# A change to a kernel

A Trainium2 kernel in raw Bass for eight cores. Each change is traced through the code before it is run; then its result is given, and at the end why.

## The inputs

From the reference program:

~~~python
kernel_name = 'mk_hybrid_d1_jaxref_1024_02ed6e'
~~~

The reference program's inputs, by name, type and shape, before any split over the cores:

~~~text
L0_attn_a_x: float32 [16, 2048, 1024]
L0_attn_a_Wq: float32 [1024, 1024]
L0_attn_a_bq: float32 [1024]
L0_attn_a_Wk: float32 [1024, 1024]
L0_attn_a_bk: float32 [1024]
L0_attn_a_Wv: float32 [1024, 1024]
L0_attn_a_bv: float32 [1024]
L0_attn_a_Wo: float32 [1024, 1024]
L0_attn_b_Wq: float32 [1024, 1024]
L0_attn_b_Wk: float32 [1024, 1024]
L0_attn_b_Wv: float32 [1024, 1024]
L0_attn_b_Wo: float32 [1024, 1024]
L0_attn_b_bo: float32 [1024]
L0_ffn_Wp1: float32 [1024, 128]
L0_ffn_bp1: float32 [128]
L0_ffn_Wp2: float32 [128, 8]
L0_ffn_bp2: float32 [8]
L0_ffn_W1: float32 [8, 1024, 2048]
L0_ffn_b1: float32 [8, 2048]
L0_ffn_W2: float32 [8, 2048, 1024]
L0_ffn_b2: float32 [8, 1024]
L0_ffn_Wo: float32 [1024, 1024]
L0_ffn_bo: float32 [1024]
~~~

## The kernel

This version passes the check below. Parts that the changes do not touch are left out, as marked.

~~~python
import numpy as np
from contextlib import ExitStack
import concourse.bass as bass
import concourse.mybir as mybir
from concourse.bass_utils import run_bass_kernel_spmd
from concourse.bass_core_rust import IndirectOffsetOnAxis
F32 = mybir.dt.float32
BF16 = mybir.dt.bfloat16
I32 = mybir.dt.int32
ALU = mybir.AluOpType
AX = mybir.AxisListType
AF = mybir.ActivationFunctionType
B, S, D = 16, 2048, 1024
H, HD = 16, 64
NSEQ = 2
NT = S // 128
NG = S // 512
NCH = D // 128
# ... lines 19 to 25 left out
TWO_PI_HI = float(np.float32(2 * np.pi))
TWO_PI_LO = float(2 * np.pi - np.float64(np.float32(2 * np.pi)))
KB = 1024
SEMS = (
    "const",
    "frq",
    "tab",
    "sin",
    "ld0", "ld1", "ld2", "ld3", "ld4", "ld5", "ld6", "ld7",
    "sd0", "sd1", "sd2", "sd3",
    "lns",
    "lnr",
    "lna",
    "lnv",
    "ldp",
    "bos",
    "tr",
    "tra",
    "trd",
    "wk0", "wk1", "wv0", "wv1", "wq0", "wq1", "wo0", "wo1", "bk", "bq", "bv", "bo",
    "kmm",
# ... lines 47 to 52 stand in the diff
    "vmm",
# ... lines 54 to 62 stand in the diff
    "om",
    "res",
    "xl",
    "rl0", "rl1", "rl2", "rl3", "bo3",
    "rpe",
    "rac",
    "rdv",
    "rpl",
    "g10", "g11", "g12", "g13", "g14", "g15", "g16", "g17",
    "g20", "g21", "g22", "g23", "g24", "g25", "g26", "g27",
    "gb1", "gb2",
    "hm",
    "hev",
    "rm",
    "rev",
    "prep",
    "padd",
    "bq_",
    "bk_",
    "bv_",
    "qsm",
# ... lines 84 to 98 left out
class Table:
    def __init__(self):
        self.at = {}
# ... lines 102 to 106 left out
    def N(self, sem, key=None, by=1):
        self.n[sem] = self.n.get(sem, 0) + by
        if key is not None:
            self.at[sem, key] = self.n[sem]
        return by
    def V(self, sem, key):
        return self.at[sem, key] if self.known else self.at.get((sem, key), 1)
    def last(self, sem):
        return self.n[sem]
def emit(nc, T):
    N, V, last = T.N, T.V, T.last
    es = ExitStack()
    xin = nc.dram_tensor("xin", [NSEQ, S, D], F32, kind="ExternalInput")
    yout = nc.dram_tensor("yout", [NSEQ, S, D], F32, kind="ExternalOutput")
    xs = nc.dram_tensor("xs", [NSEQ, S, D], F32, kind="Internal")
    wks = nc.dram_tensor("wks", [128, NCH, D], BF16, kind="Internal")
# ... lines 123 to 132 left out
    ]:
        dr[name] = nc.dram_tensor(name, shape, F32, kind="ExternalInput")
    sm = {name: es.enter_context(nc.semaphore(name)) for name in SEMS}
    place = [16512]
    def sb(name, shape, dt=F32):
        n = 4 if dt in (F32, I32) else 2
        for k in shape[1:]:
            n *= k
        t = nc.alloc_sbuf_tensor_at(name, shape, dt, offset=place[0])
        place[0] += (n + 31) // 32 * 32
        assert place[0] <= nc.sbuf_usable_end, name
        return t
    ident = sb("ident", [128, 128], BF16)
    psw = sb("psw", [128, 128], BF16)
# ... lines 147 to 165 left out
    w_q = put(16, "a_wq", [128, NCH, D], BF16)
    w_o = put(32, "a_wo", [128, NCH, D], BF16)
    k_sb = put(48, "k_sb", [128, NCH, S], BF16)
    w_k = put(80, "a_wk", [128, NCH, D], BF16)
    v_sb = put(80, "v_sb", [128, NT, NCH, 192], BF16)
    ring5 = [put(128 + 8 * i, f"ring5_{i}", [128, NCH, 512], BF16) for i in range(5)]
    cos_t = put(168, "cos_t", [128, S], BF16)
    sin_t = put(172, "sin_t", [128, S], BF16)
    e_sb = put(176, "e_sb", [128, 4, 1024], BF16)
    a_xe = put(176, "a_xe", [128, 2, D])
    pv_x = put(184, "pv_x", [128, 2, 512])
    pv_s = put(188, "pv_s", [128, 512])
    bv_bc = put(188, "bv_bc", [128, D], BF16)
    raw = put(190, "raw", [128, 2, 512], BF16)
    rt1 = put(192, "rt1", [128, 2, 512], BF16)
    rt2 = put(194, "rt2", [128, 2, 512], BF16)
    a_xt = put(196, "a_xt", [128, 2, D])
    a_xn = put(204, "a_xn", [128, D], BF16)
    bq_c = put(206, "bq_c", [128, NCH])
    bk_c = sb("bk_c", [128, NCH])
    x_buf = [a_xt[:, 0, :], a_xt[:, 1, :], a_xe[:, 0, :], a_xe[:, 1, :]]
    pos = put(48, "t_pos", [128, 512])
    ang = sb("t_ang", [128, 512])
    tq = sb("t_tq", [128, 512])
    tqi = sb("t_tqi", [128, 512], I32)
    tg1 = sb("t_g1", [128, 512])
# ... lines 192 to 198 stand in the diff
    class Layer:
        pass
    def layer(n, w1, w2, wo, h, xnT, rs, bo, xn, xt, more):
        f = Layer()
        f.w1 = [put(w1[i], f"w1s{n}{i}", [128, NCH, FF], BF16) for i in range(2)]
        f.w2 = [[put(o[i], f"w2s{n}{s}{i}", [128, 8, D], BF16) for i in range(2)]
                for s, o in enumerate((w2, (w1[0], w1[0] + 16)))]
        f.wo = put(wo, f"wof{n}", [128, NCH, D], BF16)
        f.h = put(h, f"h_sb{n}", [128, NFC, 512], BF16)
        f.xnT = [put(xnT[i], f"f_xnT{n}{i}", [128, NCH, 512], BF16) for i in range(2)]
        f.rs = put(rs, f"rs_sb{n}", [128, NCH, 512], BF16)
        f.bo = put(bo, f"bo_bc{n}", [128, D])
        f.xn = put(xn, f"f_xn{n}", [128, 2, D], BF16)
        f.xt = put(xt, f"f_xt{n}", [128, 8, D])
        f.r1 = put(more, f"r1_{n}", [128, 4])
        return f
    F_ = {1: layer(1, (0, 64), (136, 48), 32, 96, (152, 112), 120, 128, 132, 160, 192),
          3: layer(3, (0, 64), (32, 48), 96, 128, (120, 112), 144, 152, 156, 160, 192)}
    def router_place(tag, off, off_w):
        r = Layer()
        r.wp1 = put(off_w, f"wp1_{tag}", [128, NCH, NAV])
# ... lines 220 to 233 left out
        r.base = sb(f"sbase_{tag}", [128, 3])
# ... lines 235 to 266 left out
    bank = [es.enter_context(nc.psum_tensor(f"bank{i}", [128, 512], F32)) for i in range(4, 8)]
    half = [wide[0][:, 0, :], wide[0][:, 1, :], wide[1][:, 0, :], wide[1][:, 1, :]] + [b[:] for b in bank]
# ... lines 269 to 278 left out
        if ci < 24 and ci % (2 + s) == 2 * s:
            return 8 * s + (4 + ci // 2, (ci - 2) // 3)[s]
        return None
    def stats_at(s, ci):
        t0 = 4 if s == 0 else 8
        tt = flip_at(s, ci)
        return ([t0, t0 + 1] if ci == 0 else []) + ([tt + 2] if tt is not None and tt + 2 < NT else [])
    def ln_buf(s, t):
        return t % 4 if s == 0 else 1 if t < 8 else 1 + t % 2
    def o_buf(s, t):
        return 0 if t < 12 else ((0, 2, 3, 0), (0, 1, 2, 3))[s][t - 12]
    def ln_sem(s, t):
        return "lnv" if s == 1 and t < 8 else "lna"
    def pool_init(g):
        g.memset(ident[:], 0.0).then_inc(sm["const"], N("const"))
        g.memset(psw[:], 0.0).then_inc(sm["const"], N("const"))
        g.memset(mask2[:], 1.0).then_inc(sm["const"], N("const"))
        g.memset(sels[:], 0.0).then_inc(sm["const"], N("const"))
        g.wait_ge(sm["const"], last("const"))
        g.affine_select(out=ident[:], in_=ident[:], compare_op=ALU.not_equal,
# ... lines 299 to 313 stand in the diff
        g.memset(lnk[:], float(-np.log(SCALE_B)))
        g.iota(pos[:], pattern=[[1, 512]], base=0, channel_multiplier=0, allow_small_or_imprecise_dtypes=True)
        g.iota(rev8[:], pattern=[[-1, NEXP]], base=NEXP, channel_multiplier=0,
               allow_small_or_imprecise_dtypes=True)
        ins = g.iota(grid[:], pattern=[[128, NFC]], base=0, channel_multiplier=1,
               allow_small_or_imprecise_dtypes=True)
        ins.then_inc(sm["const"], N("const"))
        for b in range(NG):
            g.wait_ge(sm["const"], last("const"))
            g.memset(poff[32 * b:32 * b + 32, :], float(512 * b)).then_inc(sm["const"], N("const"))
        g.wait_ge(sm["const"], last("const"))
        f3 = frow[:].rearrange("p (b i) -> p b i", b=NG)
        for i in range(32):
            ins = g.memset(f3[:, :, i], float(np.float32(10000.0 ** (-i / 32.0))))
        ins.then_inc(sm["const"], N("const", "all"))
    def place(key):
        return 8 + key[1] if key[0] == 3 and key[1] < 4 else key[-1] % 8
    def pool_rstd(g, key):
        i = place(key)
        g.wait_ge(sm["lns"], V("lns", key))
        g.tensor_scalar(rn[:, i, 0:1], mv[:, i, 1:2], EPS_LN, None, ALU.add).then_inc(sm["lnr"], N("lnr"))
        g.wait_ge(sm["lnr"], last("lnr"))
        g.tensor_tensor(rn[:, i, 0:1], rn[:, i, 0:1], mhalf[:, 0:1], ALU.pow).then_inc(sm["lnr"], N("lnr"))
        g.wait_ge(sm["lnr"], last("lnr"))
        g.tensor_scalar(rn[:, i, 1:2], mv[:, i, 0:1], rn[:, i, 0:1], -1.0, ALU.mult, ALU.mult
                        ).then_inc(sm["lnr"], N("lnr", key))
    def load_w(g, n, nm, dst, src):
        for hf in range(2):
            g.dma_start(dst[:, hf * 4:hf * 4 + 4, :],
                        src.rearrange("(c p) j -> p c j", p=128)[:, hf * 4:hf * 4 + 4, :]
                        ).then_inc(sm[f"{nm}{hf}"], N(f"{nm}{hf}", n, 16))
    def pool_attn_a(g, n):
        load_w(g, n, "wk", w_k, dr["aWkT"])
        load_w(g, n, "wq", w_q, dr["aWqT"])
        load_w(g, n, "wv", w_v, dr["aWvT"])
        load_w(g, n, "wo", w_o, dr["aWoT"])
        for s in range(NSEQ):
            if s > 0:
                g.wait_ge(sm["nrm"], V("nrm", (s - 1, NG * NCH - 1)))
# ... lines 353 to 367 left out
            g.wait_ge(sm["pmm"], V("pmm", (s, "k", NG - 1, NCH - 1)))
            if s == 0:
                g.wait_ge(sm["wks"], V("wks", n))
            g.memset(v_sb[:, 0:6, :, 64:128], 1.0).then_inc(sm["ones"], N("ones", s))
# ... lines 372 to 375 left out
            for g_ in range(1, NG):
                for c in range(NCH):
                    pool_cos(g, "qev", (s, "q", g_, c), c, g_)
# ... lines 379 to 381 left out
            else:
                g.wait_ge(sm["qmm"], V("qmm", (s, "q", NG - 1, NCH - 1)))
# ... lines 384 to 387 left out
    def pool_cos(g, sem, key, c, g_):
        g.wait_ge(sm[sem], V(sem, key))
        prev = before_chunk(key, 2)
        if prev:
            g.wait_ge(sm["rope"], V("rope", prev))
        g.tensor_tensor(rt1[:, c % 2, :], raw[:, c % 2, :], cos_t[:, g_ * 512:(g_ + 1) * 512], ALU.mult
                        ).then_inc(sm["pt1"], N("pt1", key))
# ... lines 395 to 397 left out
    def before_chunk(key, by):
        i = CHUNKS.index(key) - by
        return CHUNKS[i] if i >= 0 else None
# ... lines 401 to 425 left out
    def pool_ffn(g, n):
        f = F_[n]
        if n == 1:
            g.wait_ge(sm["pv"], V("pv", (1, NG * NCH * NT - 1)))
            gather_w2(g, n, 0, range(8, NFC))
            g.wait_ge(sm["om"], V("om", (0, 1, NT - 1, 1)))
        g.wait_ge(sm["bo3"], V("bo3", n))
        load_w(g, n, "wo", f.wo, dr["fWo"])
        for G in range(2 * NG):
            if G == 1:
                pool_router_ones(g, n, 1)
            if G + 1 < 2 * NG:
                for tl in range(4):
                    pool_rstd(g, (n, (G + 1) * 4 + tl))
# ... lines 440 to 445 left out
            for tl in range(4):
                k = G * 4 + tl
# ... lines 448 to 463 left out
        if n == 1:
            g.wait_ge(sm["hm"], V("hm", (n, 2 * NG - 1, NFC - 1)))
            load_w(g, 2, "wv", x_v, dr["bWvT"])
            load_w(g, 2, "wo", x_o, dr["bWoT"])
    def pool_attn_b(g, n):
# ... lines 469 to 472 left out
        for j in range(nj):
            if j % NT == 0:
                if j > 0:
                    g.wait_ge(sm["om"], V("om", (n, j - 2, 1)))
# ... lines 477 to 487 left out
            g.tensor_tensor(qn_[:, j % 2, :].rearrange("p (h d) -> p h d", h=H),
                            eq[:, j % 2, :].rearrange("p (h d) -> p h d", h=H),
                            sm16[:, :, None].broadcast_to([128, H, HD]), ALU.mult
# ... lines 491 to 514 left out
    def load_x(sy, n, key, sem, dst, s, t):
        sy.dma_start(dst, rows(dsrc(n, s), t)).then_inc(sm[sem], N(sem, key, 16))
    def store_x(sy, n, key, src, s, t):
        i = stores[0] % 4
        if stores[0] >= 4:
            sy.wait_ge(sm[f"sd{i}"], last(f"sd{i}"))
# ... lines 521 to 526 left out
    def all_stored(sy):
        for i in range(4):
            sy.wait_ge(sm[f"sd{i}"], last(f"sd{i}"))
# ... lines 530 to 535 left out
    def store_o(sy, s, t):
        sy.wait_ge(sm["res"], V("res", (0, s, t, 1)))
# ... lines 538 to 548 left out
    def sp_attn_a(sy, n):
        sy.dma_start(bq_c[:], dr["abq_fm"][:]).then_inc(sm["bq"], N("bq", n, 16))
# ... lines 551 to 559 left out
        for s in range(NSEQ):
# ... lines 561 to 578 left out
            if s == 0:
                sy.wait_ge(sm["wks"], V("wks", n))
                sy.wait_ge(sm["pv"], V("pv", (s, NG * NCH * NT - 1)))
# ... lines 582 to 599 left out
                sy.wait_ge(sm["nrm"], V("nrm", (s, NG * NCH - 1)))
# ... lines 601 to 605 left out
            else:
# ... lines 607 to 612 left out
                sy.wait_ge(sm["pv"], V("pv", (s, NG * NCH * NT - 1)))
# ... lines 614 to 619 left out
    def sp_ffn(sy, n):
        f = F_[n]
        all_stored(sy)
        if n == 1:
            sy.wait_ge(sm["nrm"], V("nrm", (1, NG * NCH - 1)))
# ... lines 625 to 631 left out
        for k in range(nk):
            sy.wait_ge(sm["res"], V("res", (n, k, 1)))
# ... lines 634 to 648 left out
    def sp_attn_b(sy, n):
        nk = NSEQ * NT
        for k in range(nk):
            sy.wait_ge(sm["res"], V("res", (n, k, 1)))
# ... lines 653 to 675 left out
    def slot_x(s, g_):
        return ring5[(3 * s + g_) % 5]
    def slot_q(s, g_):
        return ring5[(3 * s + 4 + g_) % 5]
    def pe_a_flip(t, n, s, tt):
# ... lines 681 to 683 left out
        elif s > 0:
            t.wait_ge(sm["res"], V("res", (n, 0, NT - 1, tt % 2)))
            t.wait_ge(sm["trd"], V("trd", (n, s, 7)))
        pe_flip(t, a_xn[:], 6 + tt % 2, "tr", (n, s, tt))
    def pe_early_flip(t, sem_key):
        t.wait_ge(sm["lnv"], V("lnv", sem_key))
        pe_flip(t, a_xn[:], 6, "tr", sem_key)
# ... lines 691 to 710 left out
    def pe_chunk(t, n, s, kind, g_, c, w, wname):
        key = (s, kind, g_, c)
        prev = before_chunk(key, 2)
        if prev and prev[1:3] in (("k", 0), ("k", 1), ("k", 2), ("k", 3), ("q", 0)):
            t.wait_ge(sm["kev"], V("kev", prev))
        for cc in range(NCH):
            if c == 0 and cc % 4 == 0:
                t.wait_ge(sm[f"{wname}{cc // 4}"], V(f"{wname}{cc // 4}", n))
            ins = t.matmul(half[c % 2], w[:, cc, c * 128:(c + 1) * 128], slot_x(s, g_)[:, cc, :],
                           start=(cc == 0), stop=(cc == NCH - 1))
        ins.then_inc(sm["kmm"], N("kmm", key))
    def pe_swap(t, s, kind, g_, c):
        key = (s, kind, g_, c)
        t.wait_ge(sm["kev"], V("kev", key))
        prev = before_chunk(key, 2)
        if prev and prev[1:3] in (("k", 0), ("k", 1), ("k", 2), ("k", 3), ("q", 0)):
            t.wait_ge(sm["rope"], V("rope", (prev, "t2")))
        t.matmul(half[2 + c % 2], psw[:], raw[:, c % 2, :], start=True, stop=True
                 ).then_inc(sm["pmm"], N("pmm", key))
    def pe_tables(t):
        t.wait_ge(sm["tab"], V("tab", "cos"))
        t.wait_ge(sm["sin"], V("sin", "sin"))
# ... lines 733 to 739 stand in the diff
        return t.matmul(half[bk], slot_q(s, qg)[:, cc, tl * 128:(tl + 1) * 128],
                        w_o[:, cc, hf * 512:(hf + 1) * 512], start=(cc == 0), stop=(cc == NCH - 1))
    def pe_last_out(t, n, s, u):
        if u == 0:
            t.wait_ge(sm["nrm"], V("nrm", (s, NG * NCH - 1)))
        else:
            uu = (NG - 1) * 8 + u - 2
            t.wait_ge(sm["res"], V("res", (n, s, uu // 2, uu % 2)))
        for cc in range(NCH):
            ins = pe_out_mm(t, s, NG - 1, u, cc, 6 + u % 2)
        ins.then_inc(sm["om"], N("om", (n, s, (NG - 1) * 4 + u // 2, u % 2)))
    def pe_v(t, n, s, i, after):
        g_, tl, hf = i // 8, i // 2 % 4, i % 2
        if after is not None:
            t.wait_ge(sm["vev"], V("vev", (s, after)))
        for cc in range(NCH):
            if s == 0 and i < 2 and cc % 4 == 0:
                t.wait_ge(sm[f"wv{cc // 4}"], V(f"wv{cc // 4}", n))
            ins = t.matmul(half[4 + hf], slot_x(s, g_)[:, cc, tl * 128:(tl + 1) * 128],
                           w_v[:, cc, hf * 512:(hf + 1) * 512], start=(cc == 0), stop=(cc == NCH - 1))
# ... lines 760 to 762 left out
    def pe_attn_a(t, n, s):
# ... lines 764 to 768 left out
        else:
            for hh in range(2):
                t.wait_ge(sm["nev"], V("nev", (0, NG * NCH - 1, hh)))
                pe_v(t, n, s, vo[hh], None)
            pe_early_flip(t, (n, 1, 7))
            t.wait_ge(sm["trd"], V("trd", (n, 1, 7)))
            for u in range(8):
                pe_last_out(t, n, 0, u)
        for g_ in range(NG):
            if ln_sem(s, g_ * 4 + 3) == "lna":
                t.wait_ge(sm["tra"], V("tra", (n, s, g_ * 4 + 3)))
            for c in range(NCH):
                pe_chunk(t, n, s, "k", g_, c, w_k, "wr" if s else "wk")
                if (g_, c) != (0, 0):
                    pe_swap(t, *before_chunk((s, "k", g_, c), 1))
# ... lines 784 to 790 left out
        for c in range(NCH):
            pe_chunk(t, n, s, "q", 0, c, w_q, "wq")
            pe_swap(t, *before_chunk((s, "q", 0, c), 1))
        for j, i in enumerate(vo):
            if s == 1 and j < 2:
                continue
            if s == 1 and j == 2:
                t.wait_ge(sm["rdv"], V("rdv", (1, 0, "idx")))
            pe_v(t, n, s, i, vo[j - 2] if j > 1 else None)
            if j == 2 * s:
                pe_swap(t, s, "q", 0, NCH - 1)
        t.wait_ge(sm["rope"], V("rope", (s, "q", 0, NCH - 1)))
        def place_of(i):
            return i // 128, i // 16 % 8, i % 16
        def scores(i):
            qg, hp, kc = place_of(i)
            if kc == 0 and qg > 0:
                t.wait_ge(sm["rope"], V("rope", (s, "q", qg, hp)))
            for hh in range(2):
                r = slice(hh * 64, hh * 64 + 64)
# ... lines 811 to 872 stand in the diff
            t.wait_ge(sm["trd"], V("trd", (n, k - 2)))
        pe_flip(t, F_[n].xn[:, k % 2, :], 6 + k % 2, "tr", (n, k))
    def pe_hidden(t, n, G, fc):
        f, s = F_[n], G // NG
        if fc == 0:
            if G == 0 and n == 3:
                t.wait_ge(sm["tra"], V("tra", (3, 3)))
                t.wait_ge(sm["vcp"], V("vcp", (2, NSEQ * NT - 1, 1)))
            else:
                t.wait_ge(sm["trd"], V("trd", (n, G * 4 + 3)))
        if fc > 1 or G > 0:
            t.wait_ge(sm["hev"], V("hev", (n, G, fc - 2) if fc > 1 else (n, G - 1, NFC - 2 + fc)))
        for c in range(NCH):
            if fc == 0 and G % NG == 0:
                t.wait_ge(sm[f"g1{c}"], V(f"g1{c}", (n, s)))
            ins = t.matmul(half[fc % 2], f.w1[s][:, c, fc * 128:(fc + 1) * 128], f.xnT[G % 2][:, c, :],
                           start=(c == 0), stop=(c == NCH - 1))
        ins.then_inc(sm["hm"], N("hm", (n, G, fc)))
    def pe_ffn(t, n, done):
        f = F_[n]
        for G in range(2 * NG):
            s = G // NG
            for fc in range(done if G == 0 else 0, NFC):
# ... lines 896 to 898 left out
            for jc in range(NCH):
# ... lines 900 to 909 left out
                if G == 1 and jc % 2 == 0:
                    if jc == 0:
                        t.wait_ge(sm["res"], V("res", (n, 3, 0)))
                    pe_router(t, n, 1, jc // 2, 4)
                flips = (3, 4, 6, 7) if G == 0 else (1, 3, 5, 7)
                if jc in flips and G + 1 < 2 * NG:
                    if G == 0 and jc == 3:
                        t.wait_ge(sm["res"], V("res", (0, 1, NT - 1, 1) if n == 1 else (2, NSEQ * NT - 1, 1)))
                    f_flip(t, n, (G + 1) * 4 + flips.index(jc))
            if G == 2 * NG - 1 and n == 1:
                t.wait_ge(sm["trd"], V("trd", (n, 8 * NG - 2)))
                b_flip(t, 2, 0)
            for u in range(8):
                tl, hf = u // 2, u % 2
                k = G * 4 + tl
                if G > 0 or u > 1:
                    t.wait_ge(sm["res"], V("res", (n, k - 1, hf)))
                if G == 1 and u == 0:
                    t.wait_ge(sm["rdv"], V("rdv", (n, 1, "lg")))
                for jc in range(NCH):
                    if u == 0:
                        t.wait_ge(sm["rev"], V("rev", (n, G, jc)))
                        if G == 0 and jc % 4 == 0:
                            t.wait_ge(sm[f"wo{jc // 4}"], V(f"wo{jc // 4}", n))
                    ins = t.matmul(half[4 + hf], f.rs[:, jc, tl * 128:(tl + 1) * 128],
                                   f.wo[:, jc, hf * 512:(hf + 1) * 512], start=(jc == 0), stop=(jc == NCH - 1))
                ins.then_inc(sm["om"], N("om", (n, k, hf)))
# ... lines 937 to 941 left out
    def pe_attn_b(t, n):
# ... lines 943 to 946 left out
        def proj(j, w, wname, b0, sem):
            for hf in range(2):
                for cc in range(NCH):
                    if j == 0 and cc % 4 == 0:
                        t.wait_ge(sm[f"{wname}{cc // 4}"], V(f"{wname}{cc // 4}", n))
                    ins = t.matmul(half[b0 + hf], b_xnT[:, j % 2, cc, :], w[:, cc, hf * 512:(hf + 1) * 512],
                                   start=(cc == 0), stop=(cc == NCH - 1))
# ... lines 954 to 971 left out
        def context(j, b):
# ... lines 973 to 975 left out
            r = slice(b * 64, b * 64 + 64)
# ... lines 977 to 985 left out
        for j in range(nj + 1):
# ... lines 987 to 1002 left out
            if j < nj:
                if j > 1:
                    t.wait_ge(sm["res"], V("res", (n, j - 2, 1)))
# ... lines 1006 to 1038 left out
            if p >= 0:
# ... lines 1040 to 1044 left out
                for hf in range(2):
                    for c in range(NCH):
                        if p == 0 and c % 4 == 0:
                            t.wait_ge(sm[f"wo{c // 4}"], V(f"wo{c // 4}", n))
                        ins = t.matmul(half[6 + hf], af[:, p % 2, c, :], x_o[:, c, hf * 512:(hf + 1) * 512],
                                       start=(c == 0), stop=(c == NCH - 1))
                    ins.then_inc(sm["om"], N("om", (n, p, hf)))
# ... lines 1052 to 1059 left out
    def dve_tables(v):
        def step(ins, key=None):
            ins.then_inc(sm["tab"], N("tab", key))
            v.wait_ge(sm["tab"], last("tab"))
        v.wait_ge(sm["frq"], V("frq", "col"))
        step(v.tensor_copy(fcol[:], half[0][:, 0:1]))
        step(v.tensor_scalar(ang[:], pos[:], poff[:], fcol[:], ALU.add, ALU.mult))
        step(v.tensor_scalar(tq[:], ang[:], float(1.0 / (2 * np.pi)), 0.5, ALU.mult, ALU.add))
        step(v.tensor_copy(tqi[:], tq[:]))
        step(v.tensor_copy(tq[:], tqi[:]))
        step(v.scalar_tensor_tensor(tcb[:], tq[:], -TWO_PI_HI, ang[:], ALU.mult, ALU.add))
        for lim, cmp, fix in ((np.pi, ALU.is_gt, ALU.add), (-np.pi, ALU.is_lt, ALU.subtract)):
            step(v.tensor_single_scalar(tg1[:], tcb[:], float(lim), cmp))
            step(v.tensor_tensor(tq[:], tq[:], tg1[:], fix))
        step(v.scalar_tensor_tensor(ang[:], tq[:], -TWO_PI_HI, ang[:], ALU.mult, ALU.add))
# ... lines 1075 to 1079 left out
        step(v.tensor_scalar(tcs[:, 0, :], tcb[:], -2.0, 1.0, ALU.mult, ALU.add), "cos")
    def dve_stats(v, key, x, ld, ldkey):
# ... lines 1082 to 1086 left out
        v.wait_ge(sm["lns"], last("lns"))
        v.bn_aggr(mv[:, i, :], st6[:, i % 8, :, :]).then_inc(sm["lns"], N("lns", key))
    def dve_early(v, key, prev, ld, ldkey):
        dve_stats(v, key, x_buf[1], ld, ldkey)
        if prev:
            v.wait_ge(sm["tr"], V("tr", prev))
        v.wait_ge(sm["lnr"], V("lnr", key))
        i = place(key)
        v.tensor_scalar(a_xn[:], x_buf[1], rn[:, i, 0:1], rn[:, i, 1:2], ALU.mult, ALU.add
                        ).then_inc(sm["lnv"], N("lnv", key))
    def dve_early_out(v, key, dst):
        v.wait_ge(sm["tr"], V("tr", key))
        v.tensor_copy(dst, flip(6)).then_inc(sm["trd"], N("trd", key))
    def dve_kv_stats(v, s, t):
        b = ln_buf(s, t)
        dve_stats(v, (0, s, t), x_buf[b], f"ld{b}", (0, s, t))
    def dve_rotate(v, key, psem, bk, dst):
        s, kind, g_, c = key
        v.wait_ge(sm[psem], V(psem, key))
        v.tensor_tensor(rt2[:, c % 2, :], half[bk], sin_t[:, g_ * 512:(g_ + 1) * 512], ALU.mult
                        ).then_inc(sm["rope"], N("rope", (key, "t2")))
# ... lines 1108 to 1113 stand in the diff
        tt, hf = u // 2, u % 2
        b = o_buf(s, tt)
        if hf == 0:
            v.wait_ge(sm[f"ld{b}"], V(f"ld{b}", (0, "o", s, tt)))
        v.wait_ge(sm["om"], V("om", (0, s, tt, hf)))
        x = x_buf[b][:, hf * 512:(hf + 1) * 512]
        v.tensor_tensor(x, x, half[bk], ALU.add).then_inc(sm["res"], N("res", (0, s, tt, hf)))
    def dve_v(v, n, s, i):
        tt, hf = i // 2, i % 2
        v.wait_ge(sm["vmm"], V("vmm", (s, i)))
        v.tensor_tensor(v_sb[:, tt, hf * 4:hf * 4 + 4, :].rearrange("p c (b d) -> p c b d", b=3)[:, :, 0:3:2, :],
                        half[4 + hf].rearrange("p (c b d) -> p c b d", c=4, b=2),
                        bv_bc[:, hf * 512:(hf + 1) * 512].rearrange("p (c b d) -> p c b d", c=4, b=2),
                        ALU.add).then_inc(sm["vev"], N("vev", (s, i)))
    def dve_attn_a(v, n, s):
        vo = v_order(s)
        if s == 0:
            for tt in range(4):
                dve_kv_stats(v, s, tt)
            dve_tables(v)
        else:
            dve_early_out(v, (n, 1, 7), slot_x(1, 1)[:, :, 3 * 128:4 * 128])
# ... lines 1136 to 1140 left out
        for g_ in range(NG):
            sl = slice(g_ * 512, (g_ + 1) * 512)
            for c in range(NCH):
# ... lines 1144 to 1147 left out
                dve_rotate(v, (s, "k", g_, c), "pmm", 2 + c % 2, k_sb[:, c, sl])
                if s == 1 and (g_, c) in ((1, 2), (1, 7), (2, 4), (3, 3)):
                    dve_router(v, 1, 0, ((1, 2), (1, 7), (2, 4), (3, 3)).index((g_, c)), 4)
        for c in range(NCH):
            dve_rotate(v, (s, "q", 0, c), "pmm", 2 + c % 2, slot_q(s, 0)[:, c, :])
        if s == 0:
            v.wait_ge(sm["bv"], V("bv", (n, s)))
            v.wait_ge(sm["wks"], V("wks", n))
        for i in vo[2 * s:]:
            dve_v(v, n, s, i)
        def evict(i):
            v.wait_ge(sm["pv"], V("pv", (s, i * 16 + 15)))
            if i > 0:
                v.wait_ge(sm["nrm"], V("nrm", (s, i - 1)))
            for hh in range(2):
                v.tensor_copy(pv_x[:, hh, :], half[4 + hh]).then_inc(sm["nev"], N("nev", (s, i, hh)))
        def normalize(i):
            dst = slot_q(s, i // 8)[:, i % 8, :]
            v.wait_ge(sm["nev"], last("nev"))
            v.tensor_copy(pv_s[0:64, :], pv_x[64:128, 0, :])
            v.tensor_copy(pv_s[64:128, :], pv_x[0:64, 1, :]).then_inc(sm["nrm"], N("nrm"))
            v.wait_ge(sm["nrm"], last("nrm"))
            v.reciprocal(pv_s[:], pv_s[:]).then_inc(sm["nrm"], N("nrm"))
            v.wait_ge(sm["nrm"], last("nrm"))
            for hh in range(2):
# ... lines 1173 to 1184 stand in the diff
                                  slot_x(1, early // 4)[:, :, early % 4 * 128:(early % 4 + 1) * 128] if s == 0 else
                                  F_[1].xnT[0][:, :, early * 128:(early + 1) * 128])
                normalize(i - 1)
            if qg == NG - 1 and s == 0:
# ... lines 1189 to 1204 stand in the diff
            ins.then_inc(sm["rdv"], N("rdv", key and (n, s, key)))
            v.wait_ge(sm["rdv"], last("rdv"))
        if part != 2:
            v.wait_ge(sm["rpe"], V("rpe", (n, s, part)))
        if part == 0:
            step(v.reduce_sum(r.mean[:], half[bk][:, 0:8], axis=AX.X), "sum")
            step(v.tensor_scalar_mul(r.mean[:], r.mean[:], 1.0 / D))
            step(v.tensor_scalar(r.xl[:], r.xl[:], r.mean[:], None, ALU.subtract))
            step(v.tensor_mul(r.xq[:], r.xl[:], r.xl[:]), "sq")
        elif part == 1:
            step(v.reduce_sum(r.var[:], half[bk][:, 8:16], axis=AX.X), "sum2")
            step(v.tensor_scalar(r.var[:], r.var[:], 1.0 / D, EPS_LN, ALU.mult, ALU.add), "var")
            v.wait_ge(sm["rpl"], V("rpl", (n, s, "rstd")))
            step(v.tensor_scalar(r.xl[:], r.xl[:], r.var[:], None, ALU.mult), "xl")
        elif part == 2:
            v.wait_ge(sm["rac"], V("rac", (n, s)))
            step(v.tensor_copy(r.gateb[:], r.gate[:].broadcast_to([128, 128])), "gcb")
        else:
            v.wait_ge(sm["rl3"], V("rl3", (n, s)))
            step(v.tensor_add(r.lg[:], half[bk][:, 24:32], r.bp2[:]), "lg")
            step(v.reduce_max(r.mx[:], r.lg[:], axis=AX.X))
# ... lines 1226 to 1228 left out
            step(v.tensor_scalar(r.sel[:], r.sel[:], -1.0, float(NEXP), ALU.mult, ALU.add))
            v.tensor_scalar_mul(r.base[:, 0:1], r.sel[:], float(D))
            v.tensor_scalar_mul(r.base[:, 1:2], r.sel[:], float(FF))
            step(v.tensor_scalar_mul(r.base[:, 2:3], r.sel[:], 128.0))
            v.tensor_scalar(idxw1[:, s, :], grid[:, 0:NCH], r.base[:, 0:1], None, ALU.add)
            v.tensor_scalar(idxw2[:, s, :], grid[:], r.base[:, 1:2], None, ALU.add)
            step(v.tensor_scalar(idxb[:, s:s + 1], grid[:, 0:1], r.base[:, 2:3], None, ALU.add), "idx")
    def dve_ffn(v, n):
        f = F_[n]
        def flip_out(k):
            v.wait_ge(sm["tr"], V("tr", (n, k)))
            v.tensor_copy(f.xnT[k // 4 % 2][:, :, k % 4 * 128:(k % 4 + 1) * 128], flip(6 + k % 2)
                          ).then_inc(sm["trd"], N("trd", (n, k)))
# ... lines 1242 to 1246 left out
        for G in range(2 * NG):
            for tl in range(4):
                k = G * 4 + tl
# ... lines 1250 to 1257 left out
                v.tensor_scalar_add(f.r1[:, tl:tl + 1], rn[:, i, 0:1], 1.0).then_inc(sm["prep"], N("prep"))
                v.wait_ge(sm["prep"], last("prep"))
                x = f.xt[:, k % 8, :]
                v.tensor_scalar(x, x, f.r1[:, tl:tl + 1], rn[:, i, 1:2], ALU.mult, ALU.add
                                ).then_inc(sm["prep"], N("prep", (n, k)))
            if G + 1 < 2 * NG:
                for tl in range(4):
                    if G == 1:
                        dve_router(v, n, 1, tl, 4)
                    flip_out((G + 1) * 4 + tl)
# ... lines 1268 to 1270 left out
            for u in range(8):
# ... lines 1272 to 1274 left out
                v.wait_ge(sm["om"], V("om", (n, k, hf)))
                v.scalar_tensor_tensor(x, half[4 + hf], 0.3, x, ALU.mult, ALU.add
                                       ).then_inc(sm["res"], N("res", (n, k, hf)))
    def dve_attn_b(v, n):
# ... lines 1279 to 1283 left out
        def residual(j):
            v.wait_ge(sm["padd"], V("padd", (n, j)))
            for hf in range(2):
                x = b_xt[:, b_slot(j), hf * 512:(hf + 1) * 512]
                v.wait_ge(sm["om"], V("om", (n, j, hf)))
                v.tensor_tensor(x, x, half[6 + hf], ALU.add).then_inc(sm["res"], N("res", (n, j, hf)))
        stored(v, (1, nj - 8))
        stored(v, (1, nj - 6))
        for j in range(nj + 2):
# ... lines 1293 to 1295 left out
            if 0 <= p < nj:
                if p % NT == 0:
                    v.memset(kk[:, 0, :], EPS_B / SCALE_B).then_inc(sm["ksd"], N("ksd"))
                v.wait_ge(sm["ksd"], last("ksd"))
                v.wait_ge(sm["ks"], V("ks", (n, p)))
                v.tensor_tensor(kk[:, 1, :], kk[:, 0, :], ks8[:, :, 0], ALU.add).then_inc(sm["ksd"], N("ksd"))
                v.wait_ge(sm["ksd"], last("ksd"))
                v.reciprocal(rk[:], kk[:]).then_inc(sm["ksd"], N("ksd"))
                v.wait_ge(sm["ksd"], last("ksd"))
                v.tensor_tensor(kk[:, 0, :], kk[:, 0, :], ks8[:, :, 1], ALU.add
                                ).then_inc(sm["ksd"], N("ksd", (n, p, "rd")))
                v.wait_ge(sm["qt"], V("qt", (n, p)))
                for b in range(2):
                    ins = v.tensor_tensor(qts[:, p % 2, :, b * 64:(b + 1) * 64], flip(5)[:, :, b * 64:(b + 1) * 64],
                                          rk[:, b, :][:, :, None].broadcast_to([128, NCH, 64]), ALU.mult)
                ins.then_inc(sm["qte"], N("qte", (n, p)))
            if j < nj:
                v.wait_ge(sm["bq_"], V("bq_", (n, j, 1)))
                v.reduce_max(mx16[:], qv, axis=AX.X).then_inc(sm["qsm"], N("qsm"))
                v.wait_ge(sm["qsm"], last("qsm"))
# ... lines 1316 to 1328 left out
                v.wait_ge(sm["qsm"], last("qsm"))
# ... lines 1330 to 1334 left out
                for hf in range(2):
                    sl = slice(hf * 512, (hf + 1) * 512)
                    ins = v.scalar_tensor_tensor(kp[:, j % 2, sl], kps[hf], 0.0, ek[:, sl], ALU.max, ALU.add)
# ... lines 1338 to 1350 left out
    def act_tables(a):
        a.wait_ge(sm["tab"], V("tab", "ang"))
        a.activation(tsh[:], ang[:], AF.Sin, scale=0.5).then_inc(sm["sin"], N("sin", "half"))
        a.activation(tcs[:, 1, :], ang[:], AF.Sin).then_inc(sm["sin"], N("sin", "sin"))
        for i in range(2 * NG):
            b, dst = i // 2, (cos_t, sin_t)[i % 2]
            a.wait_ge(sm["frq"], V("frq", i))
            a.copy(dst[:, b * 512:(b + 1) * 512], half[4 + i % 2]).then_inc(sm["sin"], N("sin", i))
    def act_ln(a, key, x, dst):
        i = place(key)
        a.wait_ge(sm["lnr"], V("lnr", key))
        a.activation(dst, x, AF.Identity, bias=rn[:, i, 1:2], scale=rn[:, i, 0:1]
                     ).then_inc(sm["lna"], N("lna", key))
    def act_router(a, n, s, bk):
        r = R_[n, s]
        a.wait_ge(sm["rpe"], V("rpe", (n, s, 2)))
        a.wait_ge(sm["rl1"], V("rl1", (n, s)))
        a.activation(r.gate[:], half[bk][:, 16:17], AF.Gelu, bias=r.bp1[:]).then_inc(sm["rac"], N("rac", (n, s)))
    def act_attn_a(a, n, s):
        def tile(tt):
            if tt > 0:
                a.wait_ge(sm["tr"], V("tr", (n, s, tt - 1)))
            act_ln(a, (n, s, tt), x_buf[ln_buf(s, tt)], a_xn[:])
        def flip_out(tt):
            a.wait_ge(sm["tr"], V("tr", (n, s, tt)))
            a.copy(slot_x(s, tt // 4)[:, :, tt % 4 * 128:(tt % 4 + 1) * 128], flip(6 + tt % 2)
                   ).then_inc(sm["tra"], N("tra", (n, s, tt)))
        def chunk(kind, g_, c, bias):
            key = (s, kind, g_, c)
# ... lines 1380 to 1386 stand in the diff
                         ).then_inc(sm["kev"], N("kev", key))
        if s == 0:
            for tt in range(4):
                tile(tt)
                flip_out(tt)
            act_tables(a)
            a.wait_ge(sm["bk"], V("bk", n))
            a.wait_ge(sm["bq"], V("bq", n))
        tile(8 if s else 4)
        for g_ in range(NG):
            for c in range(NCH):
                chunk("k", g_, c, bk_c)
                tt = flip_at(s, g_ * 8 + c)
                if tt is not None:
                    flip_out(tt)
                    if tt + 1 < NT:
                        tile(tt + 1)
                if s == 1 and (g_, c) == (2, 5):
                    act_router(a, 1, 0, 4)
        for c in range(NCH):
            chunk("q", 0, c, bq_c)
        for i in range(NG * NCH * NT):
            a.wait_ge(sm["st"], V("st", (s, i)))
            if i >= 4:
                a.wait_ge(sm["pv"], V("pv", (s, i - 4)))
            a.activation(e_sb[:, i % 4, :], wide[i % 2][:].rearrange("p a b -> p (a b)"), AF.Exp, scale=INV_SCALE_A
# ... lines 1413 to 1418 left out
    def act_ffn(a, n, done):
# ... lines 1420 to 1424 left out
        for G in range(2 * NG):
# ... lines 1426 to 1430 left out
            for fc in range(done if G == 0 else 0, NFC):
# ... lines 1432 to 1436 left out
            if G > 0:
                a.wait_ge(sm["om"], V("om", (n, G * 4 - 1, 1)))
# ... lines 1439 to 1459 left out
    def act_attn_b(a, n):
# ... lines 1461 to 1467 left out
        def context_out(j, b):
# ... lines 1469 to 1476 left out
            for hh in range(2):
                r = slice(hh * 64, hh * 64 + 64)
                ins = a.copy(cn[r, b, :, r], wide[1][r, :, :].rearrange("p a (c e) -> p (a c) e", c=4)[:, :, r])
            ins.then_inc(sm["cne"], N("cne", (n, j, b)))
        def attention_out(j, b):
# ... lines 1482 to 1484 left out
            if j > 1:
                a.wait_ge(sm["om"], V("om", (n, j - 2, 1)))
# ... lines 1487 to 1593 left out
def kernel(**inputs):
# ... lines 1595 to 1598 left out
    res = run_bass_kernel_spmd(nc, in_maps, core_ids=list(range(ncores)))
    out = np.empty((B, S, D), dtype=np.float32)
    for core in range(ncores):
        out[core * NSEQ:(core + 1) * NSEQ] = np.asarray(res.results[core]["yout"]).reshape(NSEQ, S, D)
    return out
~~~

## The check

Each version is built for the chip and then run in the instruction-level simulator with its race detector on. The run must end, and the outputs must be finite and agree with the reference within bounds. A version can fail by a data race, a semaphore race, a deadlock, NaN or inf, wrong values, a read of memory that it has not written, or a refusal by the build. The simulator fills memory that was never written with NaN and refuses most reads of bytes that still belong to an earlier tile.

## Change 1, to the kernel above

~~~diff
--- before.py
+++ after.py
@@ -47,6 +47,7 @@
     "kev",
     "pmm",
     "pt1",
+    "shf",
     "rope",
     "ones",
     "wks", "wr0", "wr1",
@@ -54,9 +55,9 @@
     "vev",
     "qmm",
     "qev",
-    "qpm",
     "st",
     "ex",
+    "pvh",
     "pv",
     "nev",
     "nrm",
@@ -192,7 +193,7 @@
     tsh = sb("t_sh", [128, 512])
     tcb = sb("t_cb", [128, 512])
     tcs = sb("t_cs", [128, 2, 512], BF16)
-    sels = sb("t_sels", [128, NG, 128], BF16)
+    sels = sb("t_sels", [128, 2, NG, 128], BF16)
     frow = sb("t_frow", [1, 128])
     fcol = sb("t_fcol", [128, 1])
     poff = sb("t_poff", [128, 1])
@@ -299,15 +300,18 @@
                         fill=1.0, base=0, pattern=[[-1, 128]], channel_multiplier=1)
         p3 = psw[:].rearrange("p (i two) -> p i two", two=2)
         g.affine_select(out=p3[:, :, 0], in_=p3[:, :, 0], compare_op=ALU.not_equal,
-                        fill=-1.0, base=-1, pattern=[[-2, 64]], channel_multiplier=1)
+                        fill=1.0, base=-1, pattern=[[-2, 64]], channel_multiplier=1)
         g.affine_select(out=p3[:, :, 1], in_=p3[:, :, 1], compare_op=ALU.not_equal,
                         fill=1.0, base=0, pattern=[[-2, 64]], channel_multiplier=1)
         g.affine_select(out=mask2[:, 0:1], in_=mask2[:, 0:1], compare_op=ALU.is_ge,
                         fill=0.0, base=63, pattern=[[0, 1]], channel_multiplier=-1)
         for b in range(NG):
-            s4 = sels[:, b, :].rearrange("p (h i two) -> p h i two", h=2, two=2)
-            g.affine_select(out=s4, in_=s4, compare_op=ALU.not_equal, fill=1.0, base=-32 * b,
-                            pattern=[[0, 2], [-1, 32], [0, 2]], channel_multiplier=1)
+            for k in range(2):
+                for two in range(2):
+                    s4 = sels[:, k, b, :].rearrange("p (h i two) -> p h i two", h=2, two=2)[:, :, :, two]
+                    g.affine_select(out=s4, in_=s4, compare_op=ALU.not_equal,
+                                    fill=-1.0 if (k, two) == (1, 0) else 1.0, base=-32 * b,
+                                    pattern=[[0, 2], [-1, 32]], channel_multiplier=1)
         g.memset(v_sb[:, 6:, :, 64:128], 1.0)
         g.memset(one1[:], 1.0)
         g.memset(mhalf[:], -0.5)
@@ -733,7 +737,7 @@
         for i in range(2 * NG):
             if i > 1:
                 t.wait_ge(sm["sin"], V("sin", i - 2))
-            t.matmul(half[4 + i % 2], sels[:, i // 2, :], tcs[:, i % 2, :], start=True, stop=True
+            t.matmul(half[4 + i % 2], sels[:, i % 2, i // 2, :], tcs[:, i % 2, :], start=True, stop=True
                      ).then_inc(sm["frq"], N("frq", i))
     def pe_out_mm(t, s, qg, u, cc, bk):
         tl, hf = u // 2, u % 2
@@ -811,62 +815,91 @@
                 ins = t.matmul(wide[i % 2][:, hh, :], k_sb[r, hp, kc * 128:(kc + 1) * 128],
                                slot_q(s, qg)[r, hp, :], start=True, stop=True)
             ins.then_inc(sm["st"], N("st", (s, i)))
-        def values(i):
-            qg, hp, kc = place_of(i)
+        rows2 = (slice(0, 64), slice(64, 128))
+        def value_halves(i, rg):
+            hp, kc = i // 16 % 8, i % 16
+            if rg != turn[0]:
+                t.wait_ge(sm["pvh"], last("pvh"))
             for hh in range(2):
-                if kc == 0 and i > 0:
+                if kc == 0 and i > 0 and rg == turn[0]:
                     t.wait_ge(sm["nev"], V("nev", (s, i // 16 - 1, hh)))
-                ins = t.matmul(half[4 + hh], v_sb[:, kc, hp, hh * 64:hh * 64 + 128], e_sb[:, i % 4, hh * 512:(hh + 1) * 512],
-                               start=(kc == 0), stop=(kc == NT - 1))
+                r = rows2[hh ^ rg]
+                ins = t.matmul(half[4 + hh], v_sb[r, kc, hp, hh * 64:hh * 64 + 128],
+                               e_sb[r, i % 4, hh * 512:(hh + 1) * 512],
+                               start=(kc == 0 and rg == turn[0]), stop=(kc == NT - 1 and rg != turn[0]))
+            if rg != turn[0]:
+                ins.then_inc(sm["pv"], N("pv", (s, i)))
+            else:
+                ins.then_inc(sm["pvh"], N("pvh"))
+        def values_whole(i):
+            hp, kc = i // 16 % 8, i % 16
+            for hh in range(2):
+                ins = t.matmul(half[4 + hh], v_sb[:, kc, hp, hh * 64:hh * 64 + 128],
+                               e_sb[:, i % 4, hh * 512:(hh + 1) * 512], start=False, stop=(kc == NT - 1))
             ins.then_inc(sm["pv"], N("pv", (s, i)))
+        def early_flip(qg, r):
+            if r > 1:
+                t.wait_ge(sm["trd"], V("trd", (n, 1, r - 2) if s == 0 else (1, r - 2)))
+            else:
+                t.wait_ge(sm["qev"], V("qev", (s, "q", NG - 1, NCH - 1)))
+            pe_early_flip(t, (n, 1, r - 1) if s == 0 else (1, r - 1))
+        def query_burst(qg, r, ccs):
+            if ccs[0] == 0 and not (qg == 0 and r == 0):
+                t.wait_ge(sm["qev"], V("qev", before_chunk((s, "q", qg + 1, r), 1)))
+            for cc in ccs:
+                ins = t.matmul(half[6], w_q[:, cc, r * 128:(r + 1) * 128], slot_x(s, qg + 1)[:, cc, :],
+                               start=(cc == 0), stop=(cc == NCH - 1))
+            if cc == NCH - 1:
+                ins.then_inc(sm["qmm"], N("qmm", (s, "q", qg + 1, r)))
+        def out_burst(qg, r, ccs):
+            if ccs[0] == 0:
+                if qg == 1 and r == 0:
+                    for hf in range(2):
+                        t.wait_ge(sm[f"wo{hf}"], V(f"wo{hf}", n))
+                else:
+                    u = (qg - 1) * 8 + r - 1
+                    t.wait_ge(sm["res"], V("res", (n, s, u // 2, u % 2)))
+            for cc in ccs:
+                if r == 0:
+                    t.wait_ge(sm["nrm"], V("nrm", (s, (qg - 1) * 8 + cc)))
+                ins = pe_out_mm(t, s, qg - 1, r, cc, 7)
+            if cc == NCH - 1:
+                ins.then_inc(sm["om"], N("om", (n, s, (qg - 1) * 4 + r // 2, r % 2)))
         def between(i):
             qg, r, kc = place_of(i)
-            if kc < 8 and qg + 1 < NG:
-                if kc == 0 and not (qg == 0 and r == 0):
-                    t.wait_ge(sm["rope"], V("rope", (before_chunk((s, "q", qg + 1, r), 1), "t2")))
-                ins = t.matmul(half[6], w_q[:, kc, r * 128:(r + 1) * 128], slot_x(s, qg + 1)[:, kc, :],
-                               start=(kc == 0), stop=(kc == NCH - 1))
-                if kc == 7:
-                    ins.then_inc(sm["qmm"], N("qmm", (s, "q", qg + 1, r)))
-            if kc == 12 and qg + 1 < NG:
-                t.wait_ge(sm["qev"], V("qev", (s, "q", qg + 1, r)))
-                t.matmul(half[6], psw[:], raw[:, r % 2, :], start=True, stop=True
-                         ).then_inc(sm["qpm"], N("qpm", (s, "q", qg + 1, r)))
-            if kc == 4 and qg == NG - 1 and r > 0:
-                if r > 1 and (s == 0 or r < 5):
-                    t.wait_ge(sm["trd"], V("trd", (n, 1, r - 2) if s == 0 else (1, r - 2)))
-                else:
-                    t.wait_ge(sm["rope"], V("rope", ((s, "q", NG - 1, NCH - 1), "t2")))
-                if s == 0 or r < 5:
-                    pe_early_flip(t, (n, 1, r - 1) if s == 0 else (1, r - 1))
-            if kc >= 8 and qg > 0:
-                cc = kc - 8
-                if r == 0:
-                    t.wait_ge(sm["nrm"], V("nrm", (s, (qg - 1) * 8 + cc)))
-                    if cc == 0:
-                        for hf in range(2):
-                            t.wait_ge(sm[f"wo{hf}"], V(f"wo{hf}", n))
-                if cc == 0 and not (qg == 1 and r == 0):
-                    u = (qg - 1) * 8 + r - 1
-                    t.wait_ge(sm["res"], V("res", (n, s, u // 2, u % 2)))
-                ins = pe_out_mm(t, s, qg - 1, r, cc, 7)
-                if kc == 15:
-                    ins.then_inc(sm["om"], N("om", (n, s, (qg - 1) * 4 + r // 2, r % 2)))
+            if kc == 4 and qg == NG - 1 and r > 0 and (s == 0 or r < 5):
+                early_flip(qg, r)
+            if kc in (2, 6) and qg + 1 < NG:
+                query_burst(qg, r, range(kc - 2, kc + 2))
+            if kc in (9, 12) and qg > 0:
+                out_burst(qg, r, range(0, 4) if kc == 9 else range(4, 8))
         n_st = NG * NCH * NT
         scores(0)
         scores(1)
         t.wait_ge(sm["vev"], V("vev", (s, NG * 8 - 1)))
         t.wait_ge(sm["ones"], V("ones", s))
+        turn = [0]
         for i in range(n_st):
+            kc = i % 16
+            done = ([] if kc == 0 else [i - 1]) + ([i] if kc == 15 else [])
+            if kc < 15:
+                for j in done if i + 2 < n_st else ():
+                    value_halves(j, turn[0])
             t.wait_ge(sm["ex"], V("ex", (s, i)))
+            if kc == 15:
+                for j in done if i + 2 < n_st else ():
+                    value_halves(j, turn[0])
             if i + 2 < n_st:
                 scores(i + 2)
-            if i % 16 == 2:
-                values(i - 2)
-            between(i)
-            if i > 0 and i % 16 != 1:
-                values(i - 1)
-        values(n_st - 1)
+                between(i)
+                for j in done:
+                    value_halves(j, 1 - turn[0])
+                if done:
+                    turn[0] = 1 - turn[0]
+            else:
+                between(i)
+                for j in done:
+                    values_whole(j)
     def f_flip(t, n, k):
         t.wait_ge(sm["lna"], V("lna", (n, k)))
         if k > 5:
@@ -1108,6 +1141,17 @@
         v.wait_ge(sm["rope"], last("rope"))
         v.wait_ge(sm["pt1"], V("pt1", key))
         v.tensor_tensor(dst, rt1[:, c % 2, :], rt2[:, c % 2, :], ALU.add).then_inc(sm["rope"], N("rope", key))
+    PAIRS = [i ^ 1 for i in range(32)]
+    def dve_rotate_own(v, key, dst):
+        s, kind, g_, c = key
+        v.wait_ge(sm["qev"], V("qev", key))
+        v.stream_shuffle(rt2[:, c % 2, :], raw[:, c % 2, :], PAIRS).then_inc(sm["shf"], N("shf", key))
+        v.wait_ge(sm["shf"], last("shf"))
+        v.tensor_tensor(rt2[:, c % 2, :], rt2[:, c % 2, :], sin_t[:, g_ * 512:(g_ + 1) * 512], ALU.mult
+                        ).then_inc(sm["rope"], N("rope", (key, "t2")))
+        v.wait_ge(sm["rope"], last("rope"))
+        v.wait_ge(sm["pt1"], V("pt1", key))
+        v.tensor_tensor(dst, rt1[:, c % 2, :], rt2[:, c % 2, :], ALU.add).then_inc(sm["rope"], N("rope", key))
     def dve_last_out(v, s, u):
         dve_residual(v, s, (NG - 1) * 8 + u, 6 + u % 2)
     def dve_residual(v, s, u, bk):
@@ -1173,12 +1217,26 @@
                 r = slice(hh * 64, hh * 64 + 64)
                 ins = v.tensor_tensor(dst[r, :], pv_x[r, hh, :], pv_s[r, :], ALU.mult)
             ins.then_inc(sm["nrm"], N("nrm", (s, i)))
+        def query(i):
+            key = (s, "q", i // 8 + 1, i % 8)
+            v.wait_ge(sm["qmm"], V("qmm", key))
+            if i == 0 and s == 0:
+                v.wait_ge(sm["bq"], V("bq", n))
+            prev = before_chunk(key, 2)
+            v.wait_ge(sm["pt1"], V("pt1", prev))
+            v.tensor_scalar(raw[:, i % 2, :], half[6], bq_c[:, i % 8:i % 8 + 1], None, ALU.add
+                            ).then_inc(sm["qev"], N("qev", key))
         for i in range(NG * NCH + 1):
             qg, r = i // 8, i % 8
             if i > 0:
-                evict(i - 1)
+                if (i - 1) // 8 + 1 < NG:
+                    query(i - 1)
                 if (i - 1) // 8 > 0:
                     dve_residual(v, s, i - 1 - 8, 7)
+                evict(i - 1)
+                if (i - 1) // 8 + 1 < NG:
+                    dve_rotate_own(v, (s, "q", (i - 1) // 8 + 1, (i - 1) % 8),
+                                   slot_q(s, (i - 1) // 8 + 1)[:, (i - 1) % 8, :])
                 early = r - 1 if qg == NG - 1 and r > 0 and (s == 0 or r < 5) else None
                 if early is not None:
                     dve_early_out(v, (n, 1, early) if s == 0 else (1, early),
@@ -1189,16 +1247,6 @@
                 dve_early(v, (n, 1, r), (n, 1, r - 1) if r > 0 else (n, 0, NT - 1), "ld1", (n, 1, r))
             elif qg == NG - 1 and r < 4:
                 dve_early(v, (1, r), (1, r - 1) if r > 0 else (n, 1, NT - 1), "ldp", (1, "pre", r))
-            if qg + 1 < NG:
-                key = (s, "q", qg + 1, r)
-                v.wait_ge(sm["qmm"], V("qmm", key))
-                if i == 0 and s == 0:
-                    v.wait_ge(sm["bq"], V("bq", n))
-                prev = before_chunk(key, 2)
-                v.wait_ge(sm["pt1"], V("pt1", prev))
-                v.tensor_scalar(raw[:, r % 2, :], half[6], bq_c[:, r:r + 1], None, ALU.add
-                                ).then_inc(sm["qev"], N("qev", key))
-                dve_rotate(v, key, "qpm", 6, slot_q(s, qg + 1)[:, r, :])
     def dve_router(v, n, s, part, bk):
         r = R_[n, s]
         def step(ins, key=None):
@@ -1380,7 +1428,7 @@
             a.wait_ge(sm["kmm"], V("kmm", key))
             prev = before_chunk(key, 2)
             if prev:
-                psem = "pmm" if prev[1] == "k" or prev[2] == 0 else "qpm"
+                psem = "pmm" if prev[1] == "k" or prev[2] == 0 else "shf"
                 a.wait_ge(sm[psem], V(psem, prev))
                 a.wait_ge(sm["pt1"], V("pt1", prev))
             a.activation(raw[:, c % 2, :], half[c % 2], AF.Identity, bias=bias[:, c:c + 1]
~~~

### Trace

**Step 1. Inventory, in the diff's order.**
- SEMS: `shf` and `pvh` are added and `qpm` is removed.
- `sels` becomes [128, 2, NG, 128] bf16, 2048 bytes a partition instead of 1024.
- `pool_init`: the fill of `psw` at even columns becomes +1. `sels` is filled by 16 selects, with -1 at (k=1, two=0).
- `pe_tables`: the stationary operand is `sels[:, i % 2, i // 2, :]`.
- PE attention loop: values split into 64-row halves on banks half[4]/[5], `values_whole` at the tail, query bursts at kc 2/6 (half[6]), output bursts at kc 9/12 (half[7]), early flips waiting on `qev`.
- DVE: `dve_rotate_own` uses `stream_shuffle` on `raw` into `rt2`. Query, residual, evict and rotate are reordered.
- ACT `chunk`: `qpm` becomes `shf`.

**Step 2. Sign of the rotation.** Formerly `psw[2i+1, 2i] = -1`, so the swap gave -x[2i+1] at even rows. Now the swap gives +x[2i+1], and the sign must come from `sin_t`. In `pe_tables`, odd i reads `tcs[:, 1, :]`, written by `a.activation(tcs[:, 1, :], ang[:], AF.Sin)`, through `sels[:, 1, b, :]`. Its even columns hold -1, so `sin_t[2i]` = -sin and `sin_t[2i+1]` = +sin. Even i uses k=0, all +1, for `cos_t`. The keys' `pe_swap` times the signed table gives x0·cos − x1·sin and x1·cos + x0·sin. Negating in bf16 is exact, so the values agree.

**Step 3. The selects and the space of `sels`.** `s4[:, :, :, two]` is [128, 2, 32] and the pattern `[[0, 2], [-1, 32]]` matches it. p − 32b − i = 0 picks the same rows as before, and the two parities are disjoint elements. The whole tile is memset beforehand, with `g.wait_ge(sm["const"], last("const"))` between. The body of `put` is left out, so the exact placement of the extra 1 KiB is not shown. If these temporaries follow `t_pos` at 48, they lie under `k_sb`. DVE's first key write there follows a `pmm` from a PE swap issued after `pe_tables`, and the Trainium skill states that matmuls complete in program order.

**Step 4. The shuffle.** `PAIRS` is i^1 over 32 entries, its own inverse, so its direction cannot matter. Pairs stay inside a 32-partition group. Input and output are SBUF bf16, [128, 512]. DVE waits `qev` before the shuffle, `shf` before the multiply and `rope` before the add, so every same-engine read after write has a semaphore, as the skill's Vector page demands. `rt2` is touched by DVE alone.

Who may overwrite `raw[:, i % 2, :]` early? The next DVE writer is query i+2, later on the same queue, and it waits `pt1` of the chunk two before for Pool's read. For (s,q,1,0) the previous chunk is (s,q,0,6). PE's read of that one ended before the `pmm` waited in `dve_rotate`. For s=1, ACT's first key chunk has prev (0,q,3,6) and waits `shf` and `pt1`, both keyed. The two-chunk distance holds.

**Step 5. Half-row values: can two row tiles write one bank together?** The skill's PSUM page makes that a collision.
- i=1, turn 0: the first half of j=0 puts rows 0–63 in half[4] and rows 64–127 in half[5], start=True, then `pvh`.
- Second half, rg=1: `t.wait_ge(sm["pvh"], last("pvh"))`, then rows 64–127 to half[4] and 0–63 to half[5], then `pv`. Turn becomes 1.
- i=2, j=1, first half rg=1: half[4] again takes rows 64–127, the same tile as its last writer, so queue order suffices. Its second half waits `pvh`.
- i=15: done is [14, 15]. Both first halves run at one rg, then both second halves after `last("pvh")`. stop falls on j=15's second half.
- i=16: done is empty and turn is unchanged. At i=17, j=16 starts with kc=0 and waits `nev` for each hh.

Every change of row tile within a bank sits behind `pvh`, and the two instructions of one call target different banks. One start per bank per block clears the bits; all others accumulate. Each v row and e row enters once.

**Step 6. The tail.** At i=509 the guard 511 < 512 holds, so j=508 goes in halves. At i=510, `values_whole(509)` writes half[4] with all 128 rows and no `pvh` wait. Does that race with the last half-row write? A full-height matmul uses the row group of the preceding half, so it is not a separate tile running beside it, and the skill says matmuls start and complete in program order. The quoted collision concerns different row tiles of one tiling mode. At i=511 it runs 510 and 511, with stop at kc=15. Nothing is dropped or doubled, though this is the least fenced place on PE.

**Step 7. `e_sb` reuse.** The kc<15 call before `ex(i)` reads j=i−1, whose `ex` was waited one trip earlier. At kc=15 the call comes after `ex(i)`. ACT overwrites slot i%4 after `pv(i−4)`, which follows both halves. `pv(i−4)` is issued by PE index i−3, and `st(i)` by i−2, so `ex(i)` never needs PE to pass i first.

**Step 8. Half[6] and half[7].** The query burst of block i waits `qev` of the previous chunk, which DVE issues when it has read half[6]. The swap through half[6] is gone, so no `rope` wait is needed there. At qg=0, r=0 there is no wait, but the flips were evacuated: g_=3 keys waited `tra` for tile 15. Early flip r=1 waits `qev (s,q,3,7)`, the last reader of half[6]; later ones wait `trd`. Output bursts wait `res` of the preceding u before cc=0 and emit `om` at kc=12.

**Step 9. Is there a circular wait?** DVE trip i runs query(i−1), residual(i−9), evict(i−1), rotate(i−1), the early flip copy, then normalize(i−1).
- Trip 1 needs `qmm` from block 0, kc=6, and `pv` 15. PE block 1 then needs `nev(0)` at index 17 and `qev` at 18, both from trip 1.
- Trip 9: residual(0) needs `om` from block 8, kc=12. That burst needs `nrm` 4..7; `nrm 7` comes in trip 8, which asks only for blocks up to 7.
- Trip 25: the early copy needs the flip at block 24+1, kc=4. That flip needs `lnv` from trip 24 and `qev (3,7)` from trip 24; the value waits before it need `nev(24)`, issued earlier in trip 25.
- Scores for (qg=1, hp=0) need `rope` from trip 1; hp=7 needs trip 8, long before block 15.

Rotate's `pt1` comes from Pool, which needs only `qev` and `rope` two chunks earlier. DVE always asks for an earlier PE point than the one that asks for DVE.

**Step 10. Overwritten ring slots.** `slot_q(0,1)` is ring5[0], the old `slot_x(0,0)`, no longer read after the values and query 0. `slot_q(0,2)` is ring5[1]; group-1 queries ended before group-2 `qmm`. At s=1, early copies into `F_[1].xnT[0]` may lie over ring5[3], which is `slot_q(1,1)`. Its last output read precedes residual(15) in trip 24, ahead of trip 25.

**Step 11. Weighing.** No fault was found. The riskiest new access is the second-half matmul into a bank just written from the other row tile; `t.wait_ge(sm["pvh"], last("pvh"))` closes it. What remains open is the unfenced move to `values_whole`, the left-out placement lines, and any left-out rule on `stream_shuffle`. The forecast is a pass.

Verdict before the run: it passes the check (chance of passing: 80 in 100).

### Result

The version passed the check. It also gave the right result on a Trainium2 chip.

## Why change 1 passed

A near version failed with a data race:

~~~text
PsumBankConflict: PSUM bank conflict (core 0): PE WRITE(bank4) and the earlier PE WRITE(bank4) both use PSUM bank 4, partitions 0-31, and nothing orders them: the earlier instruction is PE instruction #760 and engine PE is only synchronized with PE instructions through #757. PSUM collision: two Tensor Engine matmuls from different row tiles (stationary operands at SBUF partitions 0 and 64, tiling mode 64x128) write the same PSUM bank quadrant (partitions 0-127 and 0-127) without ordering. The PE array runs different row tiles of one tiling mode concurrently; on trn2 this is NRT error 1004 (PSUM_COLLISION) at 4 or more fp32 columns per matmul and silently wrong sums at 1-2 columns.
[cut]
~~~

From that version to this one (the hunks that bear on the fault; 3 others are left out):

~~~diff
--- before.py
+++ after.py
@@ -58,4 +58,5 @@
     "st",
     "ex",
+    "pvh",
     "pv",
     "nev",
@@ -818,4 +819,6 @@
         def value_halves(i, rg):
             hp, kc = i // 16 % 8, i % 16
+            if rg != turn[0]:
+                t.wait_ge(sm["pvh"], last("pvh"))
             for hh in range(2):
                 if kc == 0 and i > 0 and rg == turn[0]:
@@ -827,4 +830,6 @@
             if rg != turn[0]:
                 ins.then_inc(sm["pv"], N("pv", (s, i)))
+            else:
+                ins.then_inc(sm["pvh"], N("pvh"))
         def values_whole(i):
             hp, kc = i // 16 % 8, i % 16
@@ -839,17 +844,14 @@
                 t.wait_ge(sm["qev"], V("qev", (s, "q", NG - 1, NCH - 1)))
             pe_early_flip(t, (n, 1, r - 1) if s == 0 else (1, r - 1))
-        def query_half(qg, r, k):
-            cc, rg = k % 8, k // 8
-            if k == 0 and not (qg == 0 and r == 0):
+        def query_burst(qg, r, ccs):
+            if ccs[0] == 0 and not (qg == 0 and r == 0):
                 t.wait_ge(sm["qev"], V("qev", before_chunk((s, "q", qg + 1, r), 1)))
-            ins = t.matmul(half[6], w_q[rows2[rg], cc, r * 128:(r + 1) * 128], slot_x(s, qg + 1)[rows2[rg], cc, :],
-                           start=(k == 0), stop=(k == 15))
-            if k == 15:
+            for cc in ccs:
+                ins = t.matmul(half[6], w_q[:, cc, r * 128:(r + 1) * 128], slot_x(s, qg + 1)[:, cc, :],
+                               start=(cc == 0), stop=(cc == NCH - 1))
+            if cc == NCH - 1:
                 ins.then_inc(sm["qmm"], N("qmm", (s, "q", qg + 1, r)))
-        def out_half(qg, r, k):
-            cc, rg = (k % 7, 1 - k // 7) if k < 14 else (7, k - 14)
-            if r == 0 and (k < 7 or k == 14):
-                t.wait_ge(sm["nrm"], V("nrm", (s, (qg - 1) * 8 + cc)))
-            if k == 0:
+        def out_burst(qg, r, ccs):
+            if ccs[0] == 0:
                 if qg == 1 and r == 0:
                     for hf in range(2):
~~~

The weakest place is the second `value_halves` call. The first call, at `rg == turn[0]`, writes `half[4]` from one 64-row stationary tile. The second writes the same bank from the other 64 rows. The PSUM page says that different row tiles may not access one bank at the same time and that software must order them. Program order on PE is not enough.

Two lines provide the order. `ins.then_inc(sm["pvh"], N("pvh"))` sits on the last matmul of the first call, and `t.wait_ge(sm["pvh"], last("pvh"))` stands before the second call. `turn[0]` then flips, so the next first half reuses the row tile just used in each bank.

The near version lacked both lines. Its message names two PE writes to bank4, which is `half[4]`, from stationary operands at partitions 0 and 64, with PE instruction #760 ahead of a synchronisation that reached only #757. In the printed lines only `value_halves` writes that bank from 64-row stationary tiles, and its row tile there changes only between a first-half call and a second-half call. The near version's `query_half` also changed row tile in `half[6]` at `k // 8`, with no wait printed between; the printed part of the message does not report that bank. Here `query_burst` contracts all 128 rows, so the tile never changes.

The trace in hindsight. The forecast was right. Step 5 decided it: it named the row-tile collision and closed it with the `pvh` wait, the same collision that the near version's message reports.

Recounted: the row tiles at indices 1, 2, 15 and 17, the guard at 509 to 511, the trips 1, 8, 9, 24 and 25, and the ring slots 0, 1 and 3.

Step 6 rested on an inference about a full-height matmul after a half-height one. The message limits its rule to "different row tiles of one tiling mode", which fits, and the simulator and chip runs found no fault there. Step 3 rested on the left-out placement lines. The run also settles the doubts over that placement and over `stream_shuffle`.

To carry over. When a contraction is split into row halves that accumulate in one PSUM bank, check that every change of row tile in that bank within one tiling mode stands behind a PE wait that implies the completion of the last matmul of the earlier tile, or behind an explicit drain; program order on PE does not provide this.
